# A change to a kernel

A Trainium2 kernel in raw Bass. Each change is traced through the code before it is run; then its result is given, and at the end why.

## The inputs

From the reference program:

~~~python
kernel_name = 'mk_xattn_seq_d1_seqx_r4_088bf2'
_drawn_inputs = setup_inputs
def setup_inputs(seed: int=0):
    np.random.seed(seed)
    _w = jnp.asarray
    def _rec_inputs():
        import jax
        import jax.numpy as jnp
        _rk = jax.random.key(seed)
        x = -0.000719 + 1.001 * jax.random.normal(jax.random.fold_in(_rk, 1), (8, 112, 320), jnp.float32)
        _lenS = 112 - jax.random.randint(jax.random.fold_in(_rk, 7), (8,), 0, max(1, 112 // 4) + 1, jnp.int32)
        _lenS2 = 375 - jax.random.randint(jax.random.fold_in(_rk, 8), (8,), 0, max(1, 375 // 4) + 1, jnp.int32)
        _ctx_2048P = jax.random.normal(jax.random.fold_in(_rk, 11), (8, 16, 512), jnp.float32)
        _ctx_2048c = jax.random.dirichlet(jax.random.fold_in(_rk, 511), 0.3 * jnp.ones((16,), jnp.float32), (8, 375))
        _ctx_2048t = jnp.einsum('bsk,bkd->bsd', _ctx_2048c, _ctx_2048P)
        _ctx_2048t = _ctx_2048t * jax.lax.rsqrt(jnp.mean(jnp.square(_ctx_2048t)) + 1e-12) * 0.953939
        ctx_2048 = 0.00257118 + 0.99863 * (_ctx_2048t + 0.3 * jax.random.normal(jax.random.fold_in(_rk, 611), (8, 375, 512), jnp.float32))
        fside_S_0 = jax.random.uniform(jax.random.fold_in(_rk, 12), (112,), jnp.float32, 0.0, 0.999706)
        return (x, ctx_2048, fside_S_0)
    x, ctx_2048, fside_S_0 = _rec_inputs()
    def _L0_xattn_setup():
        import jax, jax.numpy as jnp
        import numpy as np
        HEADS = 20
        NUM_TOKENS = 4
        IP_SCALE = 1.0
        SEM_SCALE = 0.5
        RESCALE = 1.0
        EPS = 1e-12
        def _l2norm(x, axis=-1):
            n = jnp.sqrt(jnp.sum(x * x, axis=axis, keepdims=True))
            return x / jnp.maximum(n, EPS)
        key = jax.random.key(seed)
        ks = jax.random.split(key, 10)
        B, S, C = (2, 256, 320)
        T, E = (81, 512)
        inp = {'hidden_states': jax.random.normal(ks[0], (B, S, C), jnp.float32), 'encoder_hidden_states': jax.random.normal(ks[1], (B, T, E), jnp.float32), 'spatial_mask': jax.random.uniform(ks[2], (S,), jnp.float32), 'W_q': jax.random.normal(ks[3], (C, C), jnp.float32) * C ** (-0.5), 'W_k': jax.random.normal(ks[4], (E, C), jnp.float32) * E ** (-0.5), 'W_v': jax.random.normal(ks[5], (E, C), jnp.float32) * E ** (-0.5), 'W_k_ip': jax.random.normal(ks[6], (E, C), jnp.float32) * E ** (-0.5), 'W_v_ip': jax.random.normal(ks[7], (E, C), jnp.float32) * E ** (-0.5), 'W_out': jax.random.normal(ks[8], (C, C), jnp.float32) * C ** (-0.5), 'b_out': jnp.zeros((C,), jnp.float32)}
        return inp
    _L0_xattn_all = _L0_xattn_setup()
    _L0_xattn_in = {k: v for k, v in _L0_xattn_all.items() if k in ('W_q', 'W_k', 'W_v', 'W_k_ip', 'W_v_ip', 'W_out', 'b_out')}
    del _L0_xattn_all
    return {'x': x, 'ctx_2048': ctx_2048, 'fside_S_0': fside_S_0, 'L0_xattn_W_q': _L0_xattn_in['W_q'], 'L0_xattn_W_k': _L0_xattn_in['W_k'], 'L0_xattn_W_v': _L0_xattn_in['W_v'], 'L0_xattn_W_k_ip': _L0_xattn_in['W_k_ip'], 'L0_xattn_W_v_ip': _L0_xattn_in['W_v_ip'], 'L0_xattn_W_out': _L0_xattn_in['W_out'], 'L0_xattn_b_out': _L0_xattn_in['b_out']}
def setup_inputs(seed=0):
    import zlib
    import numpy as np
    out = dict(_drawn_inputs(seed))
    spreads = {'L0_xattn_b_out': (0.0, 0.1)}
    factors = {}
    for name, (base, spread) in spreads.items():
        noise = np.random.default_rng([zlib.crc32(name.encode()), seed]).standard_normal(out[name].shape)
        drawn = base * np.exp(spread * noise) if base else spread * noise
        out[name] = jnp.asarray(drawn.astype(out[name].dtype))
    for name, factor in factors.items():
        out[name] = (out[name] * factor).astype(out[name].dtype)
    return out
~~~

## The kernel

This version passes the check below. Parts that the changes do not touch are left out, as marked.

~~~python
import numpy as np
import concourse.bass as bass
from concourse import mybir
from contextlib import ExitStack
B, S, C, E = 8, 112, 320, 512
NTOK, NIP = 375, 4
T = NTOK - NIP
H, D = 20, 16
NG = 5
TP = 384
KW = T + 1
KH = KW // 2
KT = 2 * TP
IP0 = KW
EPS = 1e-12
NP = NTOK + 1
MV = 22
ROWS = (128, 128, T - 256)
CW = (128, 128, 64)
GOFF = (0, 384, 640)
STACK = ((0, 3), (1, 2), (2, 1))
FILLS = 17
FIRST, REST = 2, 6
HH = 10
K0 = (len(STACK) + 6) * 16
WARM = 15
KQ = (len(STACK) + 6) * 16
def kq(b):
    return KQ * (b // 3) + (16 * len(STACK) if b % 3 == 0 else KQ + 16)
def spread(core, *others):
    keyed = []
    for w, units in enumerate((core,) + others):
        keyed += [((k + 0.5) / len(units), w, u) for k, u in enumerate(units)]
    return [u for _, _, u in sorted(keyed, key=lambda t: (t[0], t[1]))]
def flat(units):
    return [v for u in units for v in (u if isinstance(u, list) else [u])]
ROUNDS = ("S0 K0 m g m K1 S1 m v S2 m G0 m",
          "S0 m g m K2 m S1 v m S2 G1 m",
          "S0 m g2 T0 T1 g1 g0 m r0 G2 m S1 m pw v S2 m V0",
          "Kr S0 r1 m g m V1 m S1 m m v r2 S2 mT z V2",
          "p E g pT v cT S0 S1 o S2")
EARLY = ("m S0 m K1 g m S1 m S2 m",
         "S0 m g m S1 K2 m S2 v m m",
         "S0 m g m S1 m v S2 V0 m m",
         "Kr S0 m g m V1 m S1 m m v S2 mT V2",
         "E g v S0 S1 S2")
LATE = "p g pT v S0 cT S1 S2 o"
LAST = ("S0 g2 S1 g1 g0 S2 v T0 T1",
        "S0 r0 pw g2 S1 g1 g0 S2 v",
        "S0 r1 g2 S1 g1 r2 g0 S2 v",
        "S0 z g2 p S1 g1 g0 S2 v pT T0'",
        "g2 cT r0' pw' g1 o g0 r1' v vW r2' z' p'")
def master_schedule():
    def split(b):
        return [("E", b, 0), ("El", b, 0), ("E", b, 1), ("El", b, 1)]
    qs = [[("q", c, n) for c in range(3)] for n in range(2)]
    order = [("w", 0)] + split(0) + qs[0]
    order += [("K", 0, c) for c in range(3)] + [("Kr", 0), ("w", 1)] + qs[1] + [("kip", c) for c in range(3)] + [("vip",)] + split(1)
    order += [("G", 0, i) for i in range(3)] + [("K", 1, c) for c in range(3)] + [("Kr", 1)]
    side = [("V", 0, 0), ("V", 0, 1), ("V", 0, 2)] + [("qip", b) for b in range(B)]
    side = spread(side, [("max", 0, h) for h in range(H)])
    cut = side.index(("qip", 3))
    order += side[:cut] + split(2) + side[cut:]
    order += [("mT", 0)] + [("G", 1, i) for i in range(3)] + [("St", 0, 0), ("St", 0, 1), ("K", 2, 0), ("St", 0, 2)]
    for b in range(B):
        n, f = b + 1, b - 1
        maxes = iter([("max", n, h) for h in range(H)])
        for r, words in enumerate(LAST if n == B else ROUNDS if b else EARLY):
            g = NG * b + r
            unit = {"S0": ("St", g + 1, 0), "S1": ("St", g + 1, 1), "S2": ("St", g + 1, 2)} if g + 1 < NG * B else {}
            if g:
                unit.update({"v": ("pv", g - 1)})
            if n < B:
                unit.update({"V0": ("V", n, 0), "V1": ("V", n, 1), "V2": ("V", n, 2), "mT": ("mT", n)})
            if b and n < B:
                unit.update({"G0": ("G", n, 0), "G1": ("G", n, 1), "G2": ("G", n, 2)})
            if n + 1 < B:
                unit.update({"K0": ("K", n + 1, 0), "K1": ("K", n + 1, 1), "K2": ("K", n + 1, 2), "Kr": ("Kr", n + 1)})
            if b:
                unit.update({"T0": ("T", f, 0), "T1": ("T", f, 1), "pw": ("pw", f, 0), "r0": ("r", f, 0, 0), "r1": ("r", f, 0, 1),
                             "r2": ("r", f, 0, 2), "z": ("z", f, 0), "p": ("p", f, 0), "pT": ("pT", f), "cT": ("cT", f),
                             "o": ("o", f)})
            if n == B:
# ... lines 84 to 101 left out
    order += [("cT", b), ("ot", b, 0), ("vWo", b, 1), ("ot", b, 1), ("end", 1), ("z", b, 1), ("end", 2)]
    order += [("pT", b), ("o", b)]
    return order
def behind(order):
    out, held = [], []
    for u in order:
        if u[0] in ("K", "G") and u[1] >= 2:
            out, held = out + held, [u]
        else:
            out.append(u)
            if u[0] in ("max", "gram", "mT", "o"):
                out, held = out + held, []
    return out + held
RING = ("K", "G", "V", "T", "pT", "cT", "o", "max", "mT")
NR = 3
PRO = ("q", "kip", "vip", "qip")
def heads(b, i):
    return slice(0, H) if b < B - 1 else (slice(0, 12), slice(12, H))[i]
def build(nc, xT, xr, ctxT, ctxip, mask, wq, wk, wv, wkip, wvip, wout, bout, ident_d, hm_q, hm_v, krow, out):
    f32, bf16 = mybir.dt.float32, mybir.dt.bfloat16
    ALU = mybir.AluOpType
    ACT = mybir.ActivationFunctionType
    AX = mybir.AxisListType
    order = master_schedule()
    seq = {u: n for n, u in enumerate([u for u in order if u[0] in RING])}
    posp = {u: n for n, u in enumerate([u for u in order if u[0] in PRO])}
    kd = nc.dram_tensor("kd", [2, 3, C, TP], bf16, kind="Internal").ap()
    qd = nc.dram_tensor("qd", [2, 3, 4, C, S], bf16, kind="Internal").ap()
    vd = nc.dram_tensor("vd", [B, NIP, C], f32, kind="Internal").ap()
    ctx = ExitStack()
    with ctx:
        def sb(name, shape, dt=f32):
            return ctx.enter_context(nc.sbuf_tensor(name, shape, dt))
        def sem(name):
            return ctx.enter_context(nc.semaphore(name))
        f32r = mybir.dt.float32r
        qst = [sb(f"qst{i}", [99, H, S], bf16) for i in range(3)]
        kst = [sb(f"kst{i}", [(99, 128, 128)[i], H, TP], bf16) for i in range(3)]
# ... lines 140 to 143 left out
        wkl = sb("wkl", [128, 4, 256], f32r)
        wk2 = sb("wk2", [128, 4, 64])
        wvh = sb("wvh", [128, 4, C], f32r)
        wvl = sb("wvl", [128, 4, C], f32r)
        wo_s = sb("wo_s", [128, 3, C])
        Gh = [sb(f"Gh{i}", [128, 768], f32r) for i in range(2)]
        Gl = [sb(f"Gl{i}", [128, 768], f32r) for i in range(2)]
        Vt = [sb(f"Vt{i}", [128, 3, H, MV]) for i in range(2)]
        big = sb("big", [128, 3 * 1344])
        er = [sb(f"er{i}", [128, 1344], f32r) for i in range(2)]
        ks = sb("ks", [128, 3, KT + KH + TP - KW], bf16)
        pb = sb("pb", [128, 4 * 448])
        kr = sb("kr", [128, KT + KH])
        ET_IP = sb("ET_IP", [128, 4, B * NIP])
        kipT = sb("kipT", [128, 3, B * NIP])
        Sip = sb("Sip", [S, B, H * NIP])
        sq = sb("sq", [128, 4, B * NIP])
        nip = sb("nip", [S, B * NIP])
        vx = sb("vx", [128, 4 * C])
        bias = sb("bias", [S, C])
        mask_s = sb("mask_s", [S, 1])
        ident = sb("ident", [128, 128])
        ones = sb("ones", [128, S])
        hq = sb("hq", [128, 3, H])
        hv = sb("hv", [H * NIP, C])
        usel = sb("usel", [128, MV])
        mx = [sb(f"mx{i}", [S, H]) for i in range(2)]
        ma = sb("ma", [H, 3, S], bf16)
        mr = sb("mr", [H, S])
        OT = [sb(f"OT{i}", [128, NG, S]) for i in range(2)]
        R = sb("R", [S, H, 32])
# ... lines 175 to 180 left out
        zm = sb("zm", [S, H])
        pe_ = sb("pe_", [S, H, NIP])
        tn = sb("tn", [S, H, D])
        pTs = sb("pTs", [H * NIP, S])
        cTs = sb("cTs", [128, 3, S])
        res = [sb(f"res{i}", [S, C]) for i in range(2)]
        vrT = et[:, 0, 0:H * NIP * 3].rearrange("p (c n) -> p c n", c=3)
        vrWo = et[0:H * NIP, 1, 0:C]
        wq_s = pb[:, 0:960].rearrange("p (c n) -> p c n", c=3)
        pa, pm, pz = [pb[:, 448 * i:448 * i + 448] for i in range(2)], pb[:, 896:1344], pb[:, 1344:1792]
        spare = kst[1][:, :, :].rearrange("p h t -> p (h t)").bitcast(f32)
        qs = [spare[:, 672 * i:672 * i + 672].bitcast(bf16).rearrange("p (j n) -> p j n", j=3) for i in range(5)]
        qr = spare[:, 3360:3808]
# ... lines 194 to 204 left out
        P = [ctx.enter_context(nc.psum_tensor(f"P{i}", [128, 512], f32)) for i in range(2)]
        Y = [ctx.enter_context(nc.psum_tensor(f"Y{i}", [128, 512], f32)) for i in range(2)]
        O = ctx.enter_context(nc.psum_tensor("O", [128, 512], f32))
        PR = [ctx.enter_context(nc.psum_tensor(f"PR{i}", [128, 512], f32)) for i in range(NR)]
        pro = [P[0][:, :], P[1][:, :], Y[0][:, :], Y[1][:, :]]
        s_x = [sem(f"s_x{n}") for n in range(2)]
        s_wi = sem("s_wi")
        s_w = sem("s_w")
        s_w2 = sem("s_w2")
        s_pw = sem("s_pw")
        s_set = sem("s_set")
        s_et = sem("s_et")
        s_wk = sem("s_wk")
        s_wr_ = sem("s_wraw")
        s_wh = sem("s_wh")
        s_wl = sem("s_wl")
# ... lines 221 to 238 left out
        s_ring = sem("s_ring")
        s_free = [sem(f"s_free{i}") for i in range(NR)]
        s_kh = sem("s_kh")
        s_kres = sem("s_kres")
        s_km = sem("s_km")
        s_pad = sem("s_pad")
        s_gh = sem("s_gh")
        s_ms = sem("s_ms")
        s_mr = [sem(f"s_mr{i}") for i in range(2)]
        s_st = sem("s_st")
        s_exp = sem("s_exp")
        s_er = sem("s_er")
        s_gram = sem("s_gram")
        s_P = sem("s_P")
# ... lines 253 to 278 left out
        s_d = sem("s_d")
        s_a = sem("s_a")
        def transposed(b, n):
            cut = 3 if b == B - 1 else 4
            return (0, cut) if n == 0 else (cut, NG)
        def filled(eng, u):
            eng.wait_ge(s_ring, seq[u] + 1)
        def freed(eng, n):
            eng.wait_ge(s_free[n % NR], n // NR + 1)
        block = ctx.enter_context(nc.Block())
        def written(b):
            return 64 * b
        def q_written(eng, halves=2):
            for n in range(halves):
                eng.wait_ge(s_qw[n], 16 * 3)
        @block.sync
        def _(sp):
            def load_q(b):
                o = 0
                arrived = s_kr[b % 3] if b else s_k0
                for i, n in STACK:
                    for _ in range(n):
                        sp.dma_start(qst[b % 3][o:o + D, :, :].rearrange("d h s -> d (h s)"),
                                     qd[b // 4, i, b % 4].rearrange("(d h) s -> d (h s)", d=D)).then_inc(arrived, 16)
                        o += D
            def load_k(b):
                o = 0
                for i, n in STACK:
                    sp.dma_start(kst[b % 3][o:o + D * n, :, :].rearrange("d h t -> d (h t)"),
                                 kd[b % 2, 0:n].rearrange("j (d h) t -> (j d) (h t)", d=D)).then_inc(s_kr[b % 3], 16)
                    o += D * n
            def load_k_first():
                for hs, arrived in ((slice(0, HH), s_k0), (slice(HH, H), s_kr[0])):
                    o = 0
                    for i, n in STACK:
                        sp.dma_start(kst[0][o:o + D * n, hs, :],
                                     kd[0, 0:n].rearrange("j (d h) t -> (j d) h t", d=D)[:, hs, :]).then_inc(arrived, 16)
                        o += D * n
            def load_e(b):
                if b < B:
                    filled(sp, ("K", b - 1, 2))
                    sp.dma_start(et[:, :, :], ctxT[b]).then_inc(s_et, 16)
            def load_x(n):
                for c in range(3):
                    sp.dma_start(xT_s[0:CW[c], c, 448 * n:448 * n + 448],
                                 xT[128 * c:128 * c + CW[c], 448 * n:448 * n + 448]).then_inc(s_x[n], 16)
            load_x(0)
            sp.dma_start(wk_s, wk.rearrange("(c p) n -> p c n", p=128)).then_inc(s_wk, 16)
            sp.dma_start(et[:, :, :], ctxT[0]).then_inc(s_et, 16)
            load_x(1)
            ip = [(ET_IP[:, :, :], ctxip), (hq[:, :, :], hm_q), (wkip_s, wkip.rearrange("(c p) n -> p c n", p=128)),
                  (wvip_s, wvip.rearrange("(c p) n -> p c n", p=128))]
            first = [(kst[0][96:99, :, :], krow.rearrange("r (h t) -> r h t", h=H)), (ident[:, :], ident_d)]
            rest = [(hv[:, :], hm_v), (mask_s[:, :], mask), (bias[:, :], bout.partition_broadcast(S))]
            rest += [(wo_s[0:CW[c], c, :], wout[128 * c:128 * c + CW[c], :]) for c in range(3)]
            assert len(first) == FIRST and len(rest) == REST
            for u in order:
                if u[0] == "q":
                    c, n, w = u[1], u[2], CW[u[1]]
# ... lines 338 to 360 left out
                elif u[0] == "K" and u[2] == 2:
# ... lines 362 to 364 left out
                    if b >= 2:
                        sp.wait_ge(s_kr[(b - 2) % 3], kq(b - 2))
                        if b == 2:
                            sp.wait_ge(s_k0, K0)
                    for c in range(2):
                        sp.dma_start(kd[b % 2, :, 128 * c:128 * c + 128, :].rearrange("j p t -> p j t"),
# ... lines 371 to 426 left out
        def _(pool):
            fills = [0]
            def fill(region, value):
                pool.memset(region, value).then_inc(s_set, 1)
                fills[0] += 1
                pool.wait_ge(s_set, fills[0])
# ... lines 433 to 436 left out
            for i in range(2):
                if i:
                    fill(Gh[i][:, :].bitcast(f32), 0.0)
                fill(Gl[i][:, :].bitcast(f32), 0.0)
            fill(ones[:, :], 1.0)
            fill(usel[:, :], 0.0)
            fill(usel[:, 21:22], 1.0)
            fill(half[:, :], 0.5)
            fill(halfm[:, :], -0.5)
            pool.wait_ge(s_wl, 2)
            for i in range(2):
                fill(Vt[i][:, 2:3, :, :], 0.0)
                fill(Vt[i][:, 0:2, :, 21:22], 0.0)
# ... lines 450 to 452 left out
            chain = [0]
            def link(ins):
                chain[0] += 1
                ins.then_inc(s_pl, 1)
                pool.wait_ge(s_pl, chain[0])
            for u in order:
# ... lines 459 to 461 left out
                if u[0] == "K" and u[2] == 2 and u[1]:
# ... lines 463 to 467 left out
                    for j in range(2):
                        r, n = kr[:, 0:KT + KH], KT + KH
                        if j == 0:
                            pool.tensor_scalar(ks[:, 1, 0:n], r, 1.0, 0.0, ALU.mult, ALU.add).then_inc(s_km, 1)
                        else:
                            pool.tensor_tensor(ks[:, 2, 0:n], r, ks[:, 1, 0:n], ALU.subtract).then_inc(s_ksp, 1)
                        if j == 0:
                            pool.wait_ge(s_km, b)
# ... lines 476 to 544 left out
        def _(act):
# ... lines 546 to 548 left out
            for u in order:
                k = u[0]
                bank = PR[seq[u] % NR] if k in RING else None
                if u == ("w", 0):
                    act.wait_ge(s_wk, 16)
                    act.activation(wk2[:, :, :], wk_s[:, :, 256:C], ACT.Copy)
                    act.activation(wkh[:, :, :], wk_s[:, :, 0:256], ACT.Copy).then_inc(s_wh, 1)
                elif u == ("w", 1):
                    act.wait_ge(s_wr_, 16)
                    act.activation(wvh[:, :, :], wv_s, ACT.Copy).then_inc(s_wh, 1)
                elif k == "E":
                    b, sl = u[1], slice(2 * u[2], 2 * u[2] + 2)
                    act.wait_ge(s_et, 16 * (b + 1))
                    if b >= 2:
                        filled(act, ("V", b - 2, 2))
                    act.activation(eh[b % 2][:, sl, :], et[:, sl, :], ACT.Copy).then_inc(s_eh, 1)
                elif k in PRO:
                    act.wait_ge(s_pp, posp[u] + 1)
                    src = pro[posp[u] % 4]
                    if k == "q":
                        c, n = u[1], u[2]
                        act.activation(qT[0:CW[c], c, 448 * n:448 * n + 448], src[0:CW[c], 0:448], ACT.Copy,
                                       scale=D ** -0.5).then_inc(s_pa, 1)
                    elif k == "kip":
                        act.activation(kipT[0:CW[u[1]], u[1], :], src[0:CW[u[1]], 0:32], ACT.Copy).then_inc(s_pa, 1)
                    elif k == "vip":
                        act.activation(vip, src[0:32, 0:C], ACT.Copy).then_inc(s_pa, 1)
                    else:
                        act.activation(Sip[:, u[1], :], src[0:S, 0:80], ACT.Copy).then_inc(s_pa, 1)
                elif k == "K":
                    b, c, w = u[1], u[2], (KW, KW, KH)[u[2]]
                    filled(act, u)
                    if b:
                        act.wait_ge(s_kw, written(b))
                    act.activation(ks[:, 0, TP * c:TP * c + w], bank[:, 0:w], ACT.Copy).then_inc(s_kh, 1)
                elif k == "G":
                    b, i, r = u[1], u[2], ROWS[u[2]]
                    filled(act, u)
                    if b == 0:
                        act.wait_ge(s_set, FILLS)
                    if b >= 2:
                        act.wait_ge(s_gram, 3 * NG * (b - 1))
                    a = min(128, T - 128 * i)
                    act.activation(Gh[b % 2][0:r, GOFF[i]:GOFF[i] + a], bank[0:r, 0:a], ACT.Copy)
                    rest = T - 128 * i - a
                    if rest:
                        act.activation(Gh[b % 2][0:r, GOFF[i] + a:GOFF[i] + a + rest], bank[0:r, a:a + rest],
                                              ACT.Copy, scale=2.0)
                    if b >= 2:
                        act.wait_ge(s_pv, NG * (b - 1))
                    act.activation(Vt[b % 2][0:r, i, :, 16:20],
                                   bank[0:r, IP0 - 128 * i:NP - 128 * i].unsqueeze(1).broadcast_to([r, H, NIP]),
                                   ACT.Copy).then_inc(s_gh, 1)
                elif k == "V":
                    b, i, r = u[1], u[2], ROWS[u[2]]
                    filled(act, u)
                    if b >= 2:
                        act.wait_ge(s_pv, NG * (b - 1))
                    act.activation(Vt[b % 2][0:r, i, :, 0:D], bank[0:r, 0:C].rearrange("p (h d) -> p h d", d=D),
                                   ACT.Copy).then_inc(s_free[seq[u] % NR], 1)
                elif k == "St":
                    g, c = u[1], u[2]
                    act.wait_ge(s_st, 3 * g + c + 1)
                    if g >= 3:
                        act.wait_ge(s_pv, g - 2)
                    e = eb[g % 3][:, 448 * c:448 * c + 448]
                    act.activation(e, P[(3 * g + c) % 2][:, 0:448], ACT.Exp).then_inc(s_exp, 1)
                    act.wait_ge(s_exp, 3 * g + c + 1)
                    if g >= 2:
                        act.wait_ge(s_gram, 3 * (g - 1))
                    act.activation(er[g % 2][:, 448 * c:448 * c + 448], e, ACT.Copy).then_inc(s_er, 1)
                elif k == "pv":
                    g = u[1]
                    b, r = divmod(g, NG)
                    act.wait_ge(s_pv, g + 1)
                    if b >= 2:
                        filled(act, ("T", b - 2, 1))
                    sl = (g % 4) * S
                    act.activation(OT[b % 2][:, r, :], O[:, sl:sl + S], ACT.Copy).then_inc(s_ot, 1)
                elif k == "T":
                    b, n = u[1], u[2]
# ... lines 630 to 633 left out
                    act.activation(R[:, 4 * lo:4 * hi, :], bank[0:S, 0:128 * (hi - lo)].rearrange("p (h d) -> p h d", d=32),
                                   ACT.Copy).then_inc(s_free[seq[u] % NR], 1)
                elif k == "z":
                    hs = heads(u[1], u[2])
# ... lines 638 to 646 left out
                elif k == "vWo" and u[2] == 1:
                    act.wait_ge(s_vp, 2)
                    act.activation(vrWo, P[0][0:80, 0:C], ACT.Copy).then_inc(s_va, 1)
                elif k == "pT":
                    filled(act, u)
                    act.activation(pTs[:, :], bank[0:80, 0:S], ACT.Copy).then_inc(s_free[seq[u] % NR], 1)
                elif k == "cT0":
                    act.wait_ge(s_cp, 1)
                    act.activation(cTs[:, 0, :], Y[0][:, 0:S], ACT.Copy).then_inc(s_ca, 1)
                elif k == "cT" and u[1] == B - 1:
                    filled(act, u)
# ... lines 658 to 664 left out
        def _(dve):
            chain = [0]
            def link(ins):
                chain[0] += 1
                ins.then_inc(s_d, 1)
                dve.wait_ge(s_d, chain[0])
            dve.memset(O[:, :], 0.0).then_inc(s_o, 1)
            for u in behind(order):
# ... lines 673 to 685 left out
                if k == "q":
# ... lines 687 to 694 left out
                    link(dve.tensor_copy(o[:, 1, :], r))
                    dve.tensor_tensor(o[:, 2, :], r, o[:, 1, :], ALU.subtract).then_inc(s_spl, 1)
                elif u == ("V", 0, 0):
                    dve.wait_ge(s_wi, 16 * 4)
                    dve.tensor_tensor(sq[:, :, :], ET_IP[:, :, :], ET_IP[:, :, :], ALU.mult).then_inc(s_sq, 1)
                    for c, w in enumerate(CW):
                        dve.wait_ge(s_pa, posp[("kip", c)] + 1)
                        src = kipT[0:w, c, :].rearrange("p (b n) -> p b n", b=B).unsqueeze(2).broadcast_to([w, B, H, NIP])
                        m = hq[0:w, c, :].unsqueeze(1).unsqueeze(3).broadcast_to([w, B, H, NIP])
                        dve.tensor_tensor(kblk[0:w, c, :, :].rearrange("p b (h n) -> p b h n", n=NIP), src, m,
                                          ALU.mult).then_inc(s_kb, 1)
                elif k == "K":
                    b, c, w = u[1], u[2], (KW, KW, KH)[u[2]]
# ... lines 708 to 710 left out
                    dve.tensor_tensor(kr[:, TP * c:TP * c + w], bank[:, 0:w], ks[:, 0, TP * c:TP * c + w],
                                      ALU.subtract).then_inc(s_kres, 1)
                    dve.wait_ge(s_kres, 3 * b + c + 1)
                    dve.sem_inc(s_free[seq[u] % NR], 1)
                    if b == 0:
# ... lines 716 to 718 left out
                        link(dve.tensor_copy(ks[:, 1, sl], kr[:, sl]))
                        dve.tensor_tensor(ks[:, 2, sl], kr[:, sl], ks[:, 1, sl], ALU.subtract).then_inc(s_k0s, 1)
                elif k == "G":
                    b, i, r = u[1], u[2], ROWS[u[2]]
                    if b == 0:
                        dve.wait_ge(s_set, FILLS)
                    dve.wait_ge(s_gh, 3 * b + i + 1)
                    gh, gl = Gh[b % 2], Gl[b % 2]
                    a = min(128, T - 128 * i)
                    rest = T - 128 * i - a
                    o = GOFF[i]
                    low = dve.tensor_tensor(gl[0:r, o:o + a], bank[0:r, 0:a], gh[0:r, o:o + a].bitcast(f32), ALU.subtract)
                    if rest:
                        low = dve.scalar_tensor_tensor(gl[0:r, o + a:o + a + rest], bank[0:r, a:a + rest], 2.0,
                                                       gh[0:r, o + a:o + a + rest].bitcast(f32), ALU.mult, ALU.subtract)
                    low.then_inc(s_free[seq[u] % NR], 1)
                elif k == "max":
                    b, h = u[1], u[2]
                    filled(dve, u)
                    dve.tensor_reduce(mx[b % 2][:, h:h + 1], bank[0:S, 0:T], AX.X, ALU.max).then_inc(s_free[seq[u] % NR], 1)
                elif k == "mT":
                    b = u[1]
# ... lines 741 to 744 left out
                    link(dve.tensor_scalar(ma[:, 0, :], p, -1.0, None, ALU.mult))
                    dve.scalar_tensor_tensor(mr[:, :], p, -1.0, ma[:, 0, :], ALU.mult, ALU.subtract).then_inc(s_free[seq[u] % NR], 1)
                    freed(dve, seq[u])
                    link(dve.tensor_copy(ma[:, 1, :], mr[:, :]))
                    dve.tensor_tensor(ma[:, 2, :], mr[:, :], ma[:, 1, :], ALU.subtract).then_inc(s_ms, 1)
                elif k == "gram":
                    g, j = u[1], u[2]
                    y = 3 * g + 2 - j
                    dve.wait_ge(s_gram, y + 1)
                    if y == 0:
                        dve.wait_ge(s_pa, len(posp))
# ... lines 756 to 759 left out
                    dve.tensor_tensor((pz, pm, pa[g % 2])[j], eb[g % 3][:, 448 * j:448 * j + 448], Y[y % 2][:, 0:448],
                                      ALU.mult).then_inc(s_P, 1)
                elif k == "T" and u == ("T", 0, 1):
                    dve.wait_ge(s_nq, 3)
                    dve.tensor_scalar(nip[:, :], nip[:, :], EPS, None, ALU.max).then_inc(s_nip, 1)
                    dve.wait_ge(s_nip, 1)
                    dve.reciprocal(nip[:, :], nip[:, :]).then_inc(s_nip, 1)
                    dve.wait_ge(s_nip, 2)
                    dve.tensor_scalar(nip[:, :], nip[:, :], 0.5, None, ALU.mult).then_inc(s_nip, 1)
                elif k == "end":
                    b, hs = B - 1, heads(B - 1, 1)
# ... lines 771 to 832 left out
        def _(pe):
            def mm(o, st, mv, start, stop, **kw):
                return pe.matmul(o, st, mv, start=start, stop=stop, **kw)
# ... lines 836 to 838 left out
            for u in order:
# ... lines 840 to 844 left out
                if k in PRO:
# ... lines 846 to 866 left out
                    else:
                        b = u[1]
                        if b == 0:
                            pe.wait_ge(s_sq, 1)
                            pe.wait_ge(s_o, 1)
                            pe.wait_ge(s_set, FILLS)
                            for i in range(4):
                                last = mm(O[0:S, 0:32], ones[:, :], sq[:, i, :], i == 0, i == 3)
# ... lines 875 to 879 left out
                elif k == "K":
# ... lines 881 to 891 left out
                    else:
                        for i in range(4):
                            for n in range(2):
                                last = mm(bank[64 * n:64 * n + 64, 0:KH], wk2[:, i, :], et[:, i, KH * n:KH * n + KH], i == 0, i == 3)
                    last.then_inc(s_ring, 1)
                elif k == "G":
                    b, j, r = u[1], u[2], ROWS[u[2]]
                    d = bank[0:r, 0:NP - 128 * j]
                    for i in range(4):
                        th, tl = eh[b % 2][:, i, :], el[b % 2][:, i, :]
                        sl, ml = slice(128 * j, 128 * j + r), slice(128 * j, NP)
                        mm(d, th[:, sl], th[:, ml], i == 0, False)
                        mm(d, th[:, sl], tl[:, ml], False, False)
                        last = mm(d, tl[:, sl], th[:, ml], False, i == 3)
                    last.then_inc(s_ring, 1)
                elif k == "V":
                    b, j, r = u[1], u[2], ROWS[u[2]]
                    if b == 0:
                        pe.wait_ge(s_wl, 2)
                    sl = slice(128 * j, 128 * j + r)
                    for i in range(4):
                        mm(bank[0:r, 0:C], eh[b % 2][:, i, sl], wvh[:, i, :], i == 0, False)
                        mm(bank[0:r, 0:C], eh[b % 2][:, i, sl], wvl[:, i, :], False, False)
                        last = mm(bank[0:r, 0:C], el[b % 2][:, i, sl], wvh[:, i, :], False, i == 3)
                    last.then_inc(s_ring, 1)
                elif k == "max":
                    b, h = u[1], u[2]
                    if b == 0 and h == 0:
                        pe.wait_ge(s_k0, K0)
                    if h == (0 if b else HH):
                        pe.wait_ge(s_kr[b % 3], kq(b))
                    mm(bank[0:S, 0:T], qst[b % 3][0:96, h, :], kst[b % 3][0:96, h, 0:T], True, True).then_inc(s_ring, 1)
                elif k == "mT":
                    b = u[1]
                    if b == 0:
                        pe.wait_ge(s_w, 16 * FIRST)
                    freed(pe, seq[("max", b, H - 1)])
                    pe.transpose(bank[0:H, 0:S], mx[b % 2][:, :], ident[0:S, 0:S]).then_inc(s_ring, 1)
                elif k == "St":
                    g, c = u[1], u[2]
                    b, r = divmod(g, NG)
                    n = 3 * g + c
                    if n == 0:
                        pe.wait_ge(s_set, FILLS)
                        pe.wait_ge(s_pa, len(posp))
                    if n >= 2:
# ... lines 938 to 945 left out
                elif k == "gram":
                    g, j = u[1], u[2]
                    b, r = divmod(g, NG)
                    y = 3 * g + 2 - j
                    if y >= 2:
                        pe.wait_ge(s_P, y - 1)
                    if j == 2 and r == 0:
                        freed(pe, seq[("G", b, 2)])
                    if j == 2:
                        pe.wait_ge(s_er, 3 * g + 3)
                    d = Y[y % 2][:, 0:448]
                    for i in range(j + 1):
                        o = GOFF[i] + 128 * (j - i)
                        mv = er[g % 2][:, 448 * i:448 * i + 448]
                        mm(d, Gh[b % 2][:, o:o + 128], mv, i == 0, False)
                        last = mm(d, Gl[b % 2][:, o:o + 128], mv, False, i == j)
                    last.then_inc(s_gram, 1)
                elif k == "pv":
                    g = u[1]
                    b, r = divmod(g, NG)
                    if g == 0:
                        pe.wait_ge(s_nq, 3)
# ... lines 968 to 986 left out
                elif k == "T":
                    b, n = u[1], u[2]
                    lo, hi = transposed(b, n)
                    pe.wait_ge(s_ot, NG * b + hi)
                    for r in range(lo, hi):
                        last = pe.transpose(bank[0:S, 128 * (r - lo):128 * (r - lo) + 128], OT[b % 2][:, r, :], ident[:, :])
                    last.then_inc(s_ring, 1)
                elif k == "pT":
                    b = u[1]
                    pe.wait_ge(s_p, b + (2 if b == B - 1 else 1))
                    pe.transpose(bank[0:80, 0:S], pe_[:, :, :].rearrange("p h n -> p (h n)"), ident[0:S, 0:S]).then_inc(s_ring, 1)
                elif k == "cT0":
                    b = u[1]
# ... lines 1000 to 1050 left out
                elif k == "o":
                    b = u[1]
                    if b == 0:
                        pe.wait_ge(s_w2, 16 * REST)
                    freed(pe, seq[("cT", b)])
                    for c in range(3):
                        last = mm(bank[0:S, 0:C], cTs[0:CW[c], c, :], wo_s[0:CW[c], c, :], c == 0, c == 2)
                    last.then_inc(s_ring, 1)
def kernel(x, ctx_2048, fside_S_0, L0_xattn_W_q, L0_xattn_W_k, L0_xattn_W_v, L0_xattn_W_k_ip, L0_xattn_W_v_ip,
           L0_xattn_W_out, L0_xattn_b_out):
# ... lines 1061 to 1073 left out
    krow = np.zeros((3, H, TP), ml_dtypes.bfloat16)
    krow[:, :, :T] = 1
    arrays = {
# ... lines 1077 to 1083 left out
        "wk": np.ascontiguousarray(np.asarray(L0_xattn_W_k)[:, by_d]),
        "wv": np.ascontiguousarray(L0_xattn_W_v),
        "wkip": np.ascontiguousarray(np.asarray(L0_xattn_W_k_ip)[:, by_d]),
        "wvip": np.ascontiguousarray(L0_xattn_W_v_ip),
        "wout": np.ascontiguousarray(L0_xattn_W_out),
        "bout": np.ascontiguousarray(L0_xattn_b_out),
        "ident_d": np.eye(128, dtype=np.float32),
        "hm_q": np.ascontiguousarray(hm_q),
        "hm_v": np.ascontiguousarray(hm_v),
    }
    nc = bacc.Bacc("TRN2", target_bir_lowering=False, num_devices=1)
    args = {n: nc.dram_tensor(n, a.shape, mybir.dt.from_np(a.dtype), kind="ExternalInput").ap() for n, a in arrays.items()}
    out = nc.dram_tensor("out", (B, S, C), mybir.dt.float32, kind="ExternalOutput").ap()
# ... lines 1097 to 1100 left out
~~~

## The check

Each version is built for the chip and then run in the instruction-level simulator with its race detector on. The run must end, and the outputs must be finite and agree with the reference within bounds. A version can fail by a data race, a semaphore race, a deadlock, NaN or inf, wrong values, a read of memory that it has not written, or a refusal by the build. The simulator fills memory that was never written with NaN and refuses most reads of bytes that still belong to an earlier tile.

## Change 1, to the kernel above

~~~diff
--- before.py
+++ after.py
@@ -18,9 +18,11 @@
 ROWS = (128, 128, T - 256)
 CW = (128, 128, 64)
 GOFF = (0, 384, 640)
+LOFF = (0, 256)
+TINY = 1e-30
 STACK = ((0, 3), (1, 2), (2, 1))
-FILLS = 17
-FIRST, REST = 2, 6
+FILLS = 19
+FIRST, REST = 1, 6
 HH = 10
 K0 = (len(STACK) + 6) * 16
 WARM = 15
@@ -34,15 +36,15 @@
     return [u for _, _, u in sorted(keyed, key=lambda t: (t[0], t[1]))]
 def flat(units):
     return [v for u in units for v in (u if isinstance(u, list) else [u])]
-ROUNDS = ("S0 K0 m g m K1 S1 m v S2 m G0 m",
-          "S0 m g m K2 m S1 v m S2 G1 m",
-          "S0 m g2 T0 T1 g1 g0 m r0 G2 m S1 m pw v S2 m V0",
-          "Kr S0 r1 m g m V1 m S1 m m v r2 S2 mT z V2",
+ROUNDS = ("S0 K0 m g m G0 S1 m v S2 m K1 m",
+          "S0 m g m D0 K2 m G1 S1 m v S2 m",
+          "S0 m T0 T1 g m D1 r0 G2 S1 m v S2 m pw V0 m",
+          "Kr S0 r1 m g m D2 V1 m S1 m m v r2 S2 mT z V2",
           "p E g pT v cT S0 S1 o S2")
 EARLY = ("m S0 m K1 g m S1 m S2 m",
-         "S0 m g m S1 K2 m S2 v m m",
-         "S0 m g m S1 m v S2 V0 m m",
-         "Kr S0 m g m V1 m S1 m m v S2 mT V2",
+         "S0 m D0 g m S1 K2 m S2 v m m",
+         "S0 m D1 g m S1 m v S2 V0 m m",
+         "Kr S0 m D2 g m V1 m S1 m m v S2 mT V2",
          "E g v S0 S1 S2")
 LATE = "p g pT v S0 cT S1 S2 o"
 LAST = ("S0 g2 S1 g1 g0 S2 v T0 T1",
@@ -56,7 +58,8 @@
     qs = [[("q", c, n) for c in range(3)] for n in range(2)]
     order = [("w", 0)] + split(0) + qs[0]
     order += [("K", 0, c) for c in range(3)] + [("Kr", 0), ("w", 1)] + qs[1] + [("kip", c) for c in range(3)] + [("vip",)] + split(1)
-    order += [("G", 0, i) for i in range(3)] + [("K", 1, c) for c in range(3)] + [("Kr", 1)]
+    order += [("G", 0, i) for i in range(3)]
+    order += [u for c in range(3) for u in (("K", 1, c), ("D", 0, c))] + [("Kr", 1)]
     side = [("V", 0, 0), ("V", 0, 1), ("V", 0, 2)] + [("qip", b) for b in range(B)]
     side = spread(side, [("max", 0, h) for h in range(H)])
     cut = side.index(("qip", 3))
@@ -74,6 +77,8 @@
                 unit.update({"V0": ("V", n, 0), "V1": ("V", n, 1), "V2": ("V", n, 2), "mT": ("mT", n)})
             if b and n < B:
                 unit.update({"G0": ("G", n, 0), "G1": ("G", n, 1), "G2": ("G", n, 2)})
+            if n < B:
+                unit.update({"D0": ("D", n, 0), "D1": ("D", n, 1), "D2": ("D", n, 2)})
             if n + 1 < B:
                 unit.update({"K0": ("K", n + 1, 0), "K1": ("K", n + 1, 1), "K2": ("K", n + 1, 2), "Kr": ("Kr", n + 1)})
             if b:
@@ -105,14 +110,16 @@
 def behind(order):
     out, held = [], []
     for u in order:
-        if u[0] in ("K", "G") and u[1] >= 2:
+        if u[0] == "K" and u[1] >= 2:
             out, held = out + held, [u]
+        elif u[0] == "G":
+            out, held = out + held + [u], [("Gl",) + u[1:]]
         else:
             out.append(u)
-            if u[0] in ("max", "gram", "mT", "o"):
+            if u[0] in ("max", "gram", "mT", "o", "K"):
                 out, held = out + held, []
     return out + held
-RING = ("K", "G", "V", "T", "pT", "cT", "o", "max", "mT")
+RING = ("K", "G", "D", "V", "T", "pT", "cT", "o", "max", "mT")
 NR = 3
 PRO = ("q", "kip", "vip", "qip")
 def heads(b, i):
@@ -147,7 +154,10 @@
         wvl = sb("wvl", [128, 4, C], f32r)
         wo_s = sb("wo_s", [128, 3, C])
         Gh = [sb(f"Gh{i}", [128, 768], f32r) for i in range(2)]
-        Gl = [sb(f"Gl{i}", [128, 768], f32r) for i in range(2)]
+        Gl = [sb(f"Gl{i}", [128, 384], f32r) for i in range(2)]
+        gc = [sb(f"gc{i}", [128, 3]) for i in range(2)]
+        grc = [sb(f"grc{i}", [128, 3]) for i in range(2)]
+        dj = [sb(f"dj{i}", [128, 128]) for i in range(3)]
         Vt = [sb(f"Vt{i}", [128, 3, H, MV]) for i in range(2)]
         big = sb("big", [128, 3 * 1344])
         er = [sb(f"er{i}", [128, 1344], f32r) for i in range(2)]
@@ -162,7 +172,7 @@
         vx = sb("vx", [128, 4 * C])
         bias = sb("bias", [S, C])
         mask_s = sb("mask_s", [S, 1])
-        ident = sb("ident", [128, 128])
+        masks = sb("masks", [128, 3 * 128])
         ones = sb("ones", [128, S])
         hq = sb("hq", [128, 3, H])
         hv = sb("hv", [H * NIP, C])
@@ -184,6 +194,7 @@
         pTs = sb("pTs", [H * NIP, S])
         cTs = sb("cTs", [128, 3, S])
         res = [sb(f"res{i}", [S, C]) for i in range(2)]
+        ident, half_upper, upper = [masks[:, 128 * i:128 * i + 128] for i in range(3)]
         vrT = et[:, 0, 0:H * NIP * 3].rearrange("p (c n) -> p c n", c=3)
         vrWo = et[0:H * NIP, 1, 0:C]
         wq_s = pb[:, 0:960].rearrange("p (c n) -> p c n", c=3)
@@ -211,6 +222,7 @@
         s_wi = sem("s_wi")
         s_w = sem("s_w")
         s_w2 = sem("s_w2")
+        s_mk = sem("s_mk")
         s_pw = sem("s_pw")
         s_set = sem("s_set")
         s_et = sem("s_et")
@@ -242,7 +254,9 @@
         s_kres = sem("s_kres")
         s_km = sem("s_km")
         s_pad = sem("s_pad")
+        s_gd = sem("s_gd")
         s_gh = sem("s_gh")
+        s_ru = sem("s_ru")
         s_ms = sem("s_ms")
         s_mr = [sem(f"s_mr{i}") for i in range(2)]
         s_st = sem("s_st")
@@ -326,9 +340,10 @@
             sp.dma_start(wk_s, wk.rearrange("(c p) n -> p c n", p=128)).then_inc(s_wk, 16)
             sp.dma_start(et[:, :, :], ctxT[0]).then_inc(s_et, 16)
             load_x(1)
+            sp.dma_start(masks[:, :], ident_d).then_inc(s_mk, 16)
             ip = [(ET_IP[:, :, :], ctxip), (hq[:, :, :], hm_q), (wkip_s, wkip.rearrange("(c p) n -> p c n", p=128)),
                   (wvip_s, wvip.rearrange("(c p) n -> p c n", p=128))]
-            first = [(kst[0][96:99, :, :], krow.rearrange("r (h t) -> r h t", h=H)), (ident[:, :], ident_d)]
+            first = [(kst[0][96:99, :, :], krow.rearrange("r (h t) -> r h t", h=H))]
             rest = [(hv[:, :], hm_v), (mask_s[:, :], mask), (bias[:, :], bout.partition_broadcast(S))]
             rest += [(wo_s[0:CW[c], c, :], wout[128 * c:128 * c + CW[c], :]) for c in range(3)]
             assert len(first) == FIRST and len(rest) == REST
@@ -440,7 +455,9 @@
                 fill(Gl[i][:, :].bitcast(f32), 0.0)
             fill(ones[:, :], 1.0)
             fill(usel[:, :], 0.0)
-            fill(usel[:, 21:22], 1.0)
+            fill(usel[:, 21:22], 2.0)
+            for i in range(2):
+                fill(gc[i][:, :], 1.0)
             fill(half[:, :], 0.5)
             fill(halfm[:, :], -0.5)
             pool.wait_ge(s_wl, 2)
@@ -583,17 +600,15 @@
                     act.activation(ks[:, 0, TP * c:TP * c + w], bank[:, 0:w], ACT.Copy).then_inc(s_kh, 1)
                 elif k == "G":
                     b, i, r = u[1], u[2], ROWS[u[2]]
-                    filled(act, u)
+                    act.wait_ge(s_gd, 3 * b + i + 1)
                     if b == 0:
                         act.wait_ge(s_set, FILLS)
                     if b >= 2:
                         act.wait_ge(s_gram, 3 * NG * (b - 1))
-                    a = min(128, T - 128 * i)
-                    act.activation(Gh[b % 2][0:r, GOFF[i]:GOFF[i] + a], bank[0:r, 0:a], ACT.Copy)
-                    rest = T - 128 * i - a
+                    rest = T - 128 * i - r
                     if rest:
-                        act.activation(Gh[b % 2][0:r, GOFF[i] + a:GOFF[i] + a + rest], bank[0:r, a:a + rest],
-                                              ACT.Copy, scale=2.0)
+                        act.activation(Gh[b % 2][0:r, GOFF[i] + r:GOFF[i] + r + rest], bank[0:r, r:r + rest],
+                                       ACT.Copy, scale=grc[b % 2][0:r, i:i + 1])
                     if b >= 2:
                         act.wait_ge(s_pv, NG * (b - 1))
                     act.activation(Vt[b % 2][0:r, i, :, 16:20],
@@ -616,7 +631,8 @@
                     act.wait_ge(s_exp, 3 * g + c + 1)
                     if g >= 2:
                         act.wait_ge(s_gram, 3 * (g - 1))
-                    act.activation(er[g % 2][:, 448 * c:448 * c + 448], e, ACT.Copy).then_inc(s_er, 1)
+                    act.activation(er[g % 2][:, 448 * c:448 * c + 448], e, ACT.Copy,
+                                   scale=gc[g // NG % 2][:, c:c + 1]).then_inc(s_er, 1)
                 elif k == "pv":
                     g = u[1]
                     b, r = divmod(g, NG)
@@ -722,16 +738,36 @@
                     b, i, r = u[1], u[2], ROWS[u[2]]
                     if b == 0:
                         dve.wait_ge(s_set, FILLS)
+                        dve.wait_ge(s_mk, 16)
+                    if b >= 2:
+                        dve.wait_ge(s_gram, 3 * NG * (b - 1))
+                    filled(dve, u)
+                    c, rc = gc[b % 2][0:r, i:i + 1], grc[b % 2][0:r, i:i + 1]
+                    low, diag = dj[i][0:r, 0:r], Gh[b % 2][0:r, GOFF[i]:GOFF[i] + r]
+                    link(dve.scalar_tensor_tensor(low, bank[0:r, 0:r], 1.0, ident[0:r, 0:r], ALU.mult, ALU.mult, accum_out=c))
+                    link(dve.tensor_scalar(c, c, TINY, None, ALU.max))
+                    dve.reciprocal(rc, c).then_inc(s_gd, 1)
+                    dve.wait_ge(s_gd, 3 * b + i + 1)
+                    link(dve.scalar_tensor_tensor(diag, bank[0:r, 0:r], rc, half_upper[0:r, 0:r], ALU.mult, ALU.mult))
+                    link(dve.scalar_tensor_tensor(low, bank[0:r, 0:r], rc, diag.bitcast(f32), ALU.mult, ALU.subtract))
+                    dve.scalar_tensor_tensor(low, low, c, upper[0:r, 0:r], ALU.mult, ALU.mult).then_inc(s_ru, 1)
+                elif k == "Gl":
+                    b, i, r = u[1], u[2], ROWS[u[2]]
+                    n = seq[("G", b, i)]
+                    o, rest = GOFF[i], T - 128 * i - r
                     dve.wait_ge(s_gh, 3 * b + i + 1)
-                    gh, gl = Gh[b % 2], Gl[b % 2]
-                    a = min(128, T - 128 * i)
-                    rest = T - 128 * i - a
-                    o = GOFF[i]
-                    low = dve.tensor_tensor(gl[0:r, o:o + a], bank[0:r, 0:a], gh[0:r, o:o + a].bitcast(f32), ALU.subtract)
                     if rest:
-                        low = dve.scalar_tensor_tensor(gl[0:r, o + a:o + a + rest], bank[0:r, a:a + rest], 2.0,
-                                                       gh[0:r, o + a:o + a + rest].bitcast(f32), ALU.mult, ALU.subtract)
-                    low.then_inc(s_free[seq[u] % NR], 1)
+                        dve.scalar_tensor_tensor(Gl[b % 2][0:r, LOFF[i]:LOFF[i] + rest], PR[n % NR][0:r, r:r + rest],
+                                                 grc[b % 2][0:r, i:i + 1], Gh[b % 2][0:r, o + r:o + r + rest].bitcast(f32),
+                                                 ALU.mult, ALU.subtract).then_inc(s_free[n % NR], 1)
+                    else:
+                        dve.sem_inc(s_free[n % NR], 1)
+                elif k == "D":
+                    b, i, r = u[1], u[2], ROWS[u[2]]
+                    filled(dve, u)
+                    diag = Gh[b % 2][0:r, GOFF[i]:GOFF[i] + r]
+                    dve.scalar_tensor_tensor(diag, bank[0:r, 0:r], grc[b % 2][0:r, i:i + 1], diag.bitcast(f32), ALU.mult,
+                                             ALU.add).then_inc(s_free[seq[u] % NR], 1)
                 elif k == "max":
                     b, h = u[1], u[2]
                     filled(dve, u)
@@ -904,6 +940,12 @@
                         mm(d, th[:, sl], tl[:, ml], False, False)
                         last = mm(d, tl[:, sl], th[:, ml], False, i == 3)
                     last.then_inc(s_ring, 1)
+                elif k == "D":
+                    b, i, r = u[1], u[2], ROWS[u[2]]
+                    pe.wait_ge(s_ru, 3 * b + i + 1)
+                    if b == 0 and i == 0:
+                        pe.wait_ge(s_mk, 16)
+                    pe.transpose(bank[0:r, 0:r], dj[i][0:r, 0:r], ident[0:r, 0:r]).then_inc(s_ring, 1)
                 elif k == "V":
                     b, j, r = u[1], u[2], ROWS[u[2]]
                     if b == 0:
@@ -925,6 +967,7 @@
                     b = u[1]
                     if b == 0:
                         pe.wait_ge(s_w, 16 * FIRST)
+                        pe.wait_ge(s_mk, 16)
                     freed(pe, seq[("max", b, H - 1)])
                     pe.transpose(bank[0:H, 0:S], mx[b % 2][:, :], ident[0:S, 0:S]).then_inc(s_ring, 1)
                 elif k == "St":
@@ -950,15 +993,18 @@
                     if y >= 2:
                         pe.wait_ge(s_P, y - 1)
                     if j == 2 and r == 0:
-                        freed(pe, seq[("G", b, 2)])
+                        for i in range(3):
+                            freed(pe, seq[("D", b, i)])
                     if j == 2:
                         pe.wait_ge(s_er, 3 * g + 3)
                     d = Y[y % 2][:, 0:448]
                     for i in range(j + 1):
                         o = GOFF[i] + 128 * (j - i)
                         mv = er[g % 2][:, 448 * i:448 * i + 448]
-                        mm(d, Gh[b % 2][:, o:o + 128], mv, i == 0, False)
-                        last = mm(d, Gl[b % 2][:, o:o + 128], mv, False, i == j)
+                        last = mm(d, Gh[b % 2][:, o:o + 128], mv, i == 0, i == j)
+                        if i < j:
+                            o = LOFF[i] + 128 * (j - i - 1)
+                            mm(d, Gl[b % 2][:, o:o + 128], mv, False, False)
                     last.then_inc(s_gram, 1)
                 elif k == "pv":
                     g = u[1]
@@ -1087,7 +1133,8 @@
         "wvip": np.ascontiguousarray(L0_xattn_W_v_ip),
         "wout": np.ascontiguousarray(L0_xattn_W_out),
         "bout": np.ascontiguousarray(L0_xattn_b_out),
-        "ident_d": np.eye(128, dtype=np.float32),
+        "ident_d": np.concatenate([np.eye(128), np.triu(np.ones((128, 128)), 1) + np.eye(128) / 2,
+                                   np.triu(np.ones((128, 128)), 1)], 1).astype(np.float32),
         "hm_q": np.ascontiguousarray(hm_q),
         "hm_v": np.ascontiguousarray(hm_v),
     }
~~~

### Trace

1. Hunks in order.
- Constants: `LOFF`, `TINY`; `FILLS` 17 to 19; `FIRST` 2 to 1.
- Schedules: new unit `D`; in `ROUNDS`, G0 moves ahead of `v` in round 0, and K1 goes last.
- Preamble: D(0,c) interleaved with K(1,c).
- `behind`: G runs at once, `Gl` is held; K now also flushes.
- `RING` gains D.
- SBUF: `Gl` 768 to 384 columns; new `gc`, `grc`, `dj`, `masks`; `ident` becomes a slice of `masks`.
- Semaphores `s_mk`, `s_gd`, `s_ru`.
- One masks DMA; `usel` column becomes 2.0; `gc` filled with 1.0.
- ACT G and er use pointer scales; DVE G/Gl/D; PE D; gram drops the diagonal `Gl` matmul; `ident_d` is 128 by 384.

2. Counts. The new fills are two `fill(gc[i][:, :], 1.0)`, so 17 + 2 = 19. `first` has one entry, and the assert holds. Masks use their own semaphore at 16. SBUF: `Gl` saves 2·384·4 = 3072 bytes; masks add 1024, dj 1536, gc and grc 48. The footprint does not grow.

3. Arithmetic: does half the gram come out right? `half_upper` is strict upper plus 0.5 on the diagonal, so the diagonal block holds G_ij/c_i above and 0.5 on it. Off-diagonal blocks now have scale 1/c_i, where the old code had 2. The sum is half the old one, and `fill(usel[:, 21:22], 2.0)` doubles it. Rows of the moving operand carry `scale=gc`, which cancels 1/c_i. The residual `low` is G·rc − diag, then times c and `upper`; transposed it sits at [j,i], and D multiplies by rc of j and adds. Row j is then multiplied by c_j, giving exactly the residual. The Vt columns 16:20 copy the raw bank, unscaled as before. The values are consistent.

4. Gram slices. i=0 has rest 243, and Gl columns 0:243; j=1 reads 0:128, j=2 reads 128:256, whose last 13 columns are the zero fill. i=1 has rest 115: columns 256:371, read 256:384. i=2 has r=115, rest=0, and no Gl read. `last` is the Gh matmul at i=j with stop true; the Gl matmul is issued only for i<j. For j=0 start and stop are both true. No unwritten read appears here: rows 115..127 of `gc` have the 1.0 fill, and ACT passed `s_set` at G(0,0).

5. Same-engine DVE order in G. The accumulator into `c` is linked, the max is linked, and the reciprocal increments `s_gd`, which DVE itself waits for before using `rc`. `diag` and the first `low` residual are linked. The last `low` increments `s_ru`, which PE's D waits on at 3b+i+1. Each instruction has at most one PSUM input. The Trainium skill on VectorE says a [P,1] statistic needs a semaphore before use as a scalar; each has one.

6. Reuse across batches. `gc[b%2]` and Gh are rewritten for b≥2 after `s_gram` ≥ 3·NG·(b−1); b=2 gives 15, all grams of batch 0, each behind `s_er`, so ACT's reads of gc are over. `dj[i]` is rewritten by G(b,i) after DVE's D(b−1,i), which waited for PE's transpose. `grc` readers are ACT G (closed by `s_gh` in Gl) and DVE itself. Closed.

7. Gram's start: does waiting on D cover Gl and ACT's Gh? DVE places Gl(b,2) before D(b,2) in `behind`: Gl2 is flushed at the following max, or for batch 0 after K(1,0), before D(0,0), or for batch 1 at K(2,0). Gl waits `s_gh`. D's completion is on the DVE queue, which completes in order. Earlier Gl increments were also waited on when PE reused those banks. Covered, as are Vt's writes.

8. Is the free count early for i=2, where `dve.sem_inc` is issued without an engine instruction? The bank reads by DVE (`diag`, `low`) were linked, and ACT's read is closed by `s_gh`. Safe.

9. Deadlock: round 0 puts G(n,0) before `v`, yet ACT in G waits `s_pv` ≥ NG·(n−1), which is the pv in that same round. Take b=1, n=2: ACT needs s_pv ≥ 5, pv(4), the `v` of round 0. PE's path to it: K0 = ring x, m x+1, m x+2, G0 x+3, S1, m x+4, v. x+3 needs K0 freed, flushed on DVE after m x+1; x+4 needs x+1. S1 needs `s_exp` of St(g,2), earlier on ACT. DVE's G0 does not wait for ACT. Gl0 waits for ACT but comes after the DVE max of x+4, and x+5 follows `v`. So PE reaches `v`, ACT resumes. No cycle in the printed lines; some waits of pv and gram are left out.

10. Other rounds. Round 1: m, m, D0, K2, m, G1, m, v. D0 needs s_ru from round 0. K2 is held until the next max; the max after G1 needs K2's bank, freed on DVE before G1. Round 2: T0, T1 are freed by ACT ahead of its G2; V0 needs Gl2, flushed after the max that follows G2. Preamble: K(1,0) takes G(0,0)'s bank, freed by Gl0, which `behind` emits before G1; K(1,1) takes G2's bank, freed by Gl2 after K(1,0). The D's follow their s_ru. After G(1,*), K(2,0) flushes Gl2 before itself. Each of rounds 0..3 still has five `m`, 20 in all.

11. Mask use. DVE G waits `s_mk` at b=0, PE D at (0,0) and mT likewise; later `ident` transposes follow on PE. A use of `ident` in left-out warm-up lines cannot be seen.

12. PSUM bank sharing. After `s_gd`, ACT reads `bank[0:r, r:r+rest]` while DVE reads `bank[0:r, 0:r]` for `diag` and `low`. The old DVE waited for `s_gh`, so this is new. Both are reads, so no value changes by order in memory terms. The Trainium skill on PSUM says reads against reads of one bank and quadrant also collide on silicon. Nothing orders the two. Whether the race detector counts two reads is not fixed by the printed lines; a data race conventionally needs a writer.

13. Builder legality: `accum_out` on `scalar_tensor_tensor` and a [P,1] pointer scale on Copy. The Trainium skill on ScalarE allows pointer scales. For `accum_out`, the needed result is a sum; the skill does not state its reduction for this form. c is a squared norm, positive, and TINY guards zero.

14. Weighing. Every write-read pair and bank count traced closes. The riskiest new access is the concurrent ACT and DVE read of the G bank (step 12), the one possible fault, a collision of reads only; the riskiest write is Gh by D, closed by `freed(pe, seq[("D", b, i)])`. The forecast is a pass, with data race by bank conflict as the runner-up.

Verdict before the run: it passes the check (chance of passing: 73 in 100).

### Result

The version failed with a data race.

~~~text
PsumBankConflict: PSUM bank conflict (core 0): Activation READ(PR0) and the earlier DVE READ(PR0) both use PSUM bank 5, partitions 0-31, and nothing orders them: the earlier instruction is DVE instruction #44 and engine Activation is only synchronized with DVE instructions through #43.
Prior Instruction I-2197 : DVE TensorScalarPtr wait:S[s_gd]>=1 out=[dt.float32r@Gh0_set:[[768, 128], [1, 128]]] in=[dt.float32@PR0_set:[[512, 128], [1, 128]], dt.float32@grc0_set:[[3, 128], [1, 1]], dt.float32@masks_set+128:[[384, 128], [1, 128]]] op0=AluOpType.mult reverse0=False op1=AluOpType.mult reverse1=False apply_transpose=False is_tensor_scalar_addr=False is_scalar_tensor_tensor=True is_tensor_tensor_scan=False negate_second_output=False  update:S[s_d]++1
Current Instruction I-891 : ACT Activation wait:S[s_set]>=19 out=[dt.float32r@Gh0_set+128:[[768, 128], [1, 243]]] in=[dt.float32@PR0_set+128:[[512, 128], [1, 243]], 0, dt.float32@grc0_set:[[3, 128], [1, 1]], 0] func=ActivationFunctionType.Copy 
  Fil
~~~

## Why change 1 failed

Another version passed the same check. Against the failing version:

~~~diff
--- before.py
+++ after.py
@@ -36,10 +36,10 @@
     return [u for _, _, u in sorted(keyed, key=lambda t: (t[0], t[1]))]
 def flat(units):
     return [v for u in units for v in (u if isinstance(u, list) else [u])]
-ROUNDS = ("S0 K0 m g m G0 S1 m v S2 m K1 m",
-          "S0 m g m D0 K2 m G1 S1 m v S2 m",
-          "S0 m T0 T1 g m D1 r0 G2 S1 m v S2 m pw V0 m",
-          "Kr S0 r1 m g m D2 V1 m S1 m m v r2 S2 mT z V2",
+ROUNDS = ("S0 K0 m K1 m g m G0 S1 m v S2 m",
+          "S0 g m D0 m K2 m G1 S1 m v S2 m",
+          "S0 g2 T0 T1 g1 g0 m D1 r0 m G2 S1 m v S2 m pw",
+          "Kr S0 r1 g m D2 V0 m S1 m V1 m v r2 m S2 m mT z V2",
           "p E g pT v cT S0 S1 o S2")
 EARLY = ("m S0 m K1 g m S1 m S2 m",
          "S0 m D0 g m S1 K2 m S2 v m m",
@@ -746,10 +746,10 @@
                     low, diag = dj[i][0:r, 0:r], Gh[b % 2][0:r, GOFF[i]:GOFF[i] + r]
                     link(dve.scalar_tensor_tensor(low, bank[0:r, 0:r], 1.0, ident[0:r, 0:r], ALU.mult, ALU.mult, accum_out=c))
                     link(dve.tensor_scalar(c, c, TINY, None, ALU.max))
-                    dve.reciprocal(rc, c).then_inc(s_gd, 1)
+                    link(dve.reciprocal(rc, c))
+                    link(dve.scalar_tensor_tensor(diag, bank[0:r, 0:r], rc, half_upper[0:r, 0:r], ALU.mult, ALU.mult))
+                    dve.scalar_tensor_tensor(low, bank[0:r, 0:r], rc, diag.bitcast(f32), ALU.mult, ALU.subtract).then_inc(s_gd, 1)
                     dve.wait_ge(s_gd, 3 * b + i + 1)
-                    link(dve.scalar_tensor_tensor(diag, bank[0:r, 0:r], rc, half_upper[0:r, 0:r], ALU.mult, ALU.mult))
-                    link(dve.scalar_tensor_tensor(low, bank[0:r, 0:r], rc, diag.bitcast(f32), ALU.mult, ALU.subtract))
                     dve.scalar_tensor_tensor(low, low, c, upper[0:r, 0:r], ALU.mult, ALU.mult).then_inc(s_ru, 1)
                 elif k == "Gl":
                     b, i, r = u[1], u[2], ROWS[u[2]]
~~~

The unit ("G", 0, 0) on DVE runs `dve.reciprocal(rc, c).then_inc(s_gd, 1)` and only afterwards reads `bank[0:r, 0:r]` twice more, for `diag` and for `low`. ACT's G branch now opens with `act.wait_ge(s_gd, 3 * b + i + 1)`, so the reciprocal alone releases it. It then reads `bank[0:r, r:r+rest]` of the same PR0, with `scale=grc[...]`. The message names the pair: DVE #44 (I-2197, the `diag` write into Gh0) and I-891 on Activation, 243 columns, synchronized only through #43, the reciprocal. The columns are disjoint, but the bank and partitions 0-31 are shared.

The rule comes from the message and from the Trainium skill's PSUM page: two engines on one bank and quadrant collide, reads against reads included, at disjoint columns too.

The repair's second hunk moves the increment of `s_gd` to the `low` instruction, the last DVE read of the bank before ACT starts; the reciprocal becomes a `link`. That is a cure: the remaining DVE instruction touches only SBUF, and `Gl` waits on `s_gh`. On the chip the result could be wrong: by the skill's PSUM page colliding reads mostly return wrong data and raise an error; this version was not run there.

The passing kernel had DVE wait `s_gh` before it read the bank.

The trace in hindsight. Step 12 found the exact pair and then dismissed it: "a data race conventionally needs a writer". It had just cited the skill's statement that reads collide, and "Nothing orders the two" was its own finding. The check reports such a PSUM bank conflict as a data race, and the skill's rule has no need of a writer; the verdict in step 14 should have followed step 12.

Step 8 stands: it asked only whether the free count comes early, and `link` closes DVE's reads of the bank and `s_gh` closes ACT's before `dve.sem_inc`. Neither orders DVE's reads before ACT's, which is the matter of step 12.

Step 9's deadlock check of the rounds was not tested by this run, which stopped at the first conflict (batch 0, since ACT's G branch waits on `s_set` only at `b == 0`, and the message shows that wait). The passing version also reorders `ROUNDS`; no run shows whether the old order was sound.

To carry over. When a change lets a second engine start on a PSUM bank, check that the semaphore it waits on covers the first engine's last access to that bank before the second starts, not just the instruction that made the needed scalar; two reads of one bank and quadrant by two engines, with nothing ordering them, count as a conflict.
